# Part 2 buffers reworked: residual staged in `y`, division into `scaled`, output stored per group from a free `score` slot, type loads halved

A Trainium2 kernel in raw Bass, reviewed for correctness before it was run.

## The reference

~~~python
import numpy as np
import jax
import jax.numpy as jnp
def _softmax(x, axis=-1):
    return jax.nn.softmax(x, axis=axis)
def _gelu(x):
    return jax.nn.gelu(x, approximate=True)
def _silu(x):
    return jax.nn.silu(x)
def _sigmoid(x):
    return jax.nn.sigmoid(x)
def _layernorm(x, axis=-1, eps=1e-05):
    m = jnp.mean(x, axis=axis, keepdims=True)
    v = jnp.var(x, axis=axis, keepdims=True)
    return (x - m) / jnp.sqrt(v + eps)
def _scatter_add(tgt, idx, src, axis=0):
    return tgt.at[idx].add(src)
def _segment_sum(src, seg, n):
    return jax.ops.segment_sum(src, seg, n)
kernel_name = 'mk_adj_resnorm_d4_adj_r2_911a40'
def setup_inputs(seed: int=0):
    np.random.seed(seed)
    _w = jnp.asarray
    def _rec_inputs():
        import jax
        import jax.numpy as jnp
        _gk = jax.random.key(seed)
        x = -0.0002928 + 1 * jax.random.normal(jax.random.fold_in(_gk, 1), (64, 128, 128), jnp.float32)
        _a = jax.random.bernoulli(jax.random.fold_in(_gk, 2), 0.0625, (64, 128, 128))
        adj = _a.astype(jnp.int32)
        return (x, adj)
    x, adj = _rec_inputs()
    def _L0_gnn_setup():
        import jax, jax.numpy as jnp
        import numpy as np
        OUT = 128
        NUM_LAYERS = 3
        def _gru_cell(inp, h, w_ih, w_hh, b_ih, b_hh):
            gi = inp @ w_ih.T + b_ih
            gh = h @ w_hh.T + b_hh
            i_r, i_z, i_n = jnp.split(gi, 3, axis=-1)
            h_r, h_z, h_n = jnp.split(gh, 3, axis=-1)
            r = jax.nn.sigmoid(i_r + h_r)
            z = jax.nn.sigmoid(i_z + h_z)
            n = jnp.tanh(i_n + r * h_n)
            return (1.0 - z) * n + z * h
        key = jax.random.key(seed)
        ks = jax.random.split(key, 8)
        B, N, D = (32, 256, 128)
        x = jax.random.normal(ks[0], (B, N, D), dtype=jnp.float32)
        adj = jax.random.randint(ks[1], (B, N, N), 0, 2, dtype=jnp.int32)
        s = 1.0 / np.sqrt(OUT)
        weight = jax.random.uniform(ks[2], (NUM_LAYERS, OUT, OUT), jnp.float32, -s, s)
        w_ih = jax.random.uniform(ks[3], (3 * OUT, OUT), jnp.float32, -s, s)
        w_hh = jax.random.uniform(ks[4], (3 * OUT, OUT), jnp.float32, -s, s)
        b_ih = jax.random.uniform(ks[5], (3 * OUT,), jnp.float32, -s, s)
        b_hh = jax.random.uniform(ks[6], (3 * OUT,), jnp.float32, -s, s)
        return {'x': x, 'adj': adj, 'weight': weight, 'w_ih': w_ih, 'w_hh': w_hh, 'b_ih': b_ih, 'b_hh': b_hh}
    _L0_gnn_all = _L0_gnn_setup()
    _L0_gnn_in = {k: v for k, v in _L0_gnn_all.items() if k in ('weight', 'w_ih', 'w_hh', 'b_ih', 'b_hh')}
    del _L0_gnn_all
    def _L1_gnn_setup():
        import jax, jax.numpy as jnp
        import numpy as np
        NEG_INF = -9000000000000000.0
        ALPHA = 0.2
        key = jax.random.key(seed)
        k1, k2, k3, k4 = jax.random.split(key, 4)
        B, N, C_IN, C_OUT, H = (8, 1024, 128, 128, 4)
        node_feats = jax.random.normal(k1, (B, N, C_IN), dtype=jnp.float32)
        adj_matrix = jax.random.randint(k2, (B, N, N), 0, 2, dtype=jnp.int32)
        eye = jnp.eye(N, dtype=jnp.int32)[None]
        adj_matrix = jnp.maximum(adj_matrix, eye)
        W = jax.random.normal(k3, (C_OUT, C_IN), dtype=jnp.float32) * (1.414 / np.sqrt(C_IN))
        b = jnp.zeros((C_OUT,), dtype=jnp.float32)
        a = jax.random.normal(k4, (H, 2 * (C_OUT // H)), dtype=jnp.float32) * 0.1
        return {'node_feats': node_feats, 'adj_matrix': adj_matrix, 'W': W, 'b': b, 'a': a}
    _L1_gnn_all = _L1_gnn_setup()
    _L1_gnn_in = {k: v for k, v in _L1_gnn_all.items() if k in ('W', 'b', 'a')}
    del _L1_gnn_all
    def _L2_gnn_setup():
        import jax, jax.numpy as jnp
        import numpy as np
        NEG_INF = -9000000000000000.0
        LEAKY_SLOPE = 0.2
        key = jax.random.key(seed)
        k1, k2, k3, k4, k5, k6 = jax.random.split(key, 6)
        B, N, D = (256, 200, 128)
        hidden = jax.random.normal(k1, (B, N, D), dtype=jnp.float32)
        adj = jax.random.randint(k2, (B, N, N), 0, 5, dtype=jnp.int32)
        a0 = jax.random.normal(k3, (D,), dtype=jnp.float32)
        a1 = jax.random.normal(k4, (D,), dtype=jnp.float32)
        a2 = jax.random.normal(k5, (D,), dtype=jnp.float32)
        a3 = jax.random.normal(k6, (D,), dtype=jnp.float32)
        return {'hidden': hidden, 'adj': adj, 'a0': a0, 'a1': a1, 'a2': a2, 'a3': a3}
    _L2_gnn_all = _L2_gnn_setup()
    _L2_gnn_in = {k: v for k, v in _L2_gnn_all.items() if k in ('a0', 'a1', 'a2', 'a3')}
    del _L2_gnn_all
    def _L3_gnn_setup():
        import jax, jax.numpy as jnp
        import numpy as np
        B, S, DIN, DOUT = (8, 1024, 128, 128)
        ALPHA = 0.2
        NEG = -9000000000000000.0
        key = jax.random.key(seed)
        k1, k2, k3, k4 = jax.random.split(key, 4)
        x = jax.random.normal(k1, (B, S, DIN), dtype=jnp.float32)
        adj = jax.random.randint(k2, (B, S, S), 0, 2, dtype=jnp.int32)
        limW = float(np.sqrt(6.0 / (DIN + DOUT)))
        lima = float(np.sqrt(6.0 / (2 * DOUT + 1)))
        W = jax.random.uniform(k3, (DOUT, DIN), jnp.float32, -limW, limW)
        a = jax.random.uniform(k4, (1, 2 * DOUT), jnp.float32, -lima, lima)
        return {'x': x, 'adj': adj, 'W': W, 'a': a}
    _L3_gnn_all = _L3_gnn_setup()
    _L3_gnn_in = {k: v for k, v in _L3_gnn_all.items() if k in ('W', 'a')}
    del _L3_gnn_all
    return {'x': x, 'adj': adj, 'L0_gnn_weight': _L0_gnn_in['weight'], 'L0_gnn_w_ih': _L0_gnn_in['w_ih'], 'L0_gnn_w_hh': _L0_gnn_in['w_hh'], 'L0_gnn_b_ih': _L0_gnn_in['b_ih'], 'L0_gnn_b_hh': _L0_gnn_in['b_hh'], 'L1_gnn_W': _L1_gnn_in['W'], 'L1_gnn_b': _L1_gnn_in['b'], 'L1_gnn_a': _L1_gnn_in['a'], 'L2_gnn_a0': _L2_gnn_in['a0'], 'L2_gnn_a1': _L2_gnn_in['a1'], 'L2_gnn_a2': _L2_gnn_in['a2'], 'L2_gnn_a3': _L2_gnn_in['a3'], 'L3_gnn_W': _L3_gnn_in['W'], 'L3_gnn_a': _L3_gnn_in['a']}
def reference(x, adj, L0_gnn_weight, L0_gnn_w_ih, L0_gnn_w_hh, L0_gnn_b_ih, L0_gnn_b_hh, L1_gnn_W, L1_gnn_b, L1_gnn_a, L2_gnn_a0, L2_gnn_a1, L2_gnn_a2, L2_gnn_a3, L3_gnn_W, L3_gnn_a):
    import jax
    import jax.numpy as jnp
    def _L0_gnn_ref(x, adj, weight, w_ih, w_hh, b_ih, b_hh):
        import jax, jax.numpy as jnp
        import numpy as np
        OUT = 128
        NUM_LAYERS = 3
        def _gru_cell(inp, h, w_ih, w_hh, b_ih, b_hh):
            gi = inp @ w_ih.T + b_ih
            gh = h @ w_hh.T + b_hh
            i_r, i_z, i_n = jnp.split(gi, 3, axis=-1)
            h_r, h_z, h_n = jnp.split(gh, 3, axis=-1)
            r = jax.nn.sigmoid(i_r + h_r)
            z = jax.nn.sigmoid(i_z + h_z)
            n = jnp.tanh(i_n + r * h_n)
            return (1.0 - z) * n + z * h
        A = (adj != 0).astype(x.dtype)
        h = x
        L = weight.shape[0]
        for i in range(L):
            m = jnp.einsum('bnd,de->bne', h, weight[i])
            aggr = jnp.einsum('bst,bsd->btd', A, m)
            h = _gru_cell(aggr, h, w_ih, w_hh, b_ih, b_hh)
        return h
    def _L1_gnn_ref(node_feats, adj_matrix, W, b, a):
        import jax, jax.numpy as jnp
        import numpy as np
        NEG_INF = -9000000000000000.0
        ALPHA = 0.2
        B, N, _ = node_feats.shape
        H, two_c = a.shape
        c = two_c // 2
        f = (jnp.einsum('bni,oi->bno', node_feats, W) + b).reshape(B, N, H, c)
        a_src, a_dst = (a[:, :c], a[:, c:])
        s_src = jnp.einsum('bnhc,hc->bnh', f, a_src)
        s_dst = jnp.einsum('bnhc,hc->bnh', f, a_dst)
        logits = jax.nn.leaky_relu(s_src[:, :, None, :] + s_dst[:, None, :, :], ALPHA)
        logits = jnp.where(adj_matrix[..., None] == 1, logits, NEG_INF)
        probs = jax.nn.softmax(logits, axis=2)
        out = jnp.einsum('bijh,bjhc->bihc', probs, f)
        return out.reshape(B, N, H * c)
    def _L2_gnn_ref(hidden, adj, a0, a1, a2, a3):
        import jax, jax.numpy as jnp
        import numpy as np
        NEG_INF = -9000000000000000.0
        LEAKY_SLOPE = 0.2
        def edge_score(a):
            s = jnp.einsum('bid,bjd->bij', hidden * a, hidden)
            return jax.nn.leaky_relu(s, LEAKY_SLOPE)
        e0, e1, e2, e3 = (edge_score(a0), edge_score(a1), edge_score(a2), edge_score(a3))
        alpha = jnp.where(adj == 1, e0, NEG_INF)
        alpha = jnp.where(adj == 2, e1, alpha)
        alpha = jnp.where(adj == 3, e2, alpha)
        alpha = jnp.where(adj == 4, e3, alpha)
        alpha = jax.nn.softmax(alpha, axis=-1)
        return jnp.matmul(alpha, hidden)
    def _L3_gnn_ref(x, adj, W, a):
        import jax, jax.numpy as jnp
        import numpy as np
        B, S, DIN, DOUT = (8, 1024, 128, 128)
        ALPHA = 0.2
        NEG = -9000000000000000.0
        h = jnp.einsum('bsf,of->bso', x, W)
        a1 = a[0, :DOUT]
        a2 = a[0, DOUT:]
        f_i = h @ a1
        f_j = h @ a2
        e = f_i[:, :, None] + f_j[:, None, :]
        e = jnp.where(e >= 0, e, ALPHA * e)
        att = jnp.where(adj > 0, e, NEG)
        att = jax.nn.softmax(att, axis=2)
        h_prime = jnp.einsum('bij,bjo->bio', att, h)
        return h_prime
    x = _layernorm(x + _L0_gnn_ref(x, adj, L0_gnn_weight, L0_gnn_w_ih, L0_gnn_w_hh, L0_gnn_b_ih, L0_gnn_b_hh), axis=-1)
    x = _layernorm(x + _L1_gnn_ref(x, adj, L1_gnn_W, L1_gnn_b, L1_gnn_a), axis=-1)
    x = _layernorm(x + _L2_gnn_ref(x, adj, L2_gnn_a0, L2_gnn_a1, L2_gnn_a2, L2_gnn_a3), axis=-1)
    x = _layernorm(x + _L3_gnn_ref(x, adj, L3_gnn_W, L3_gnn_a), axis=-1)
    return x
_drawn_inputs = setup_inputs
def setup_inputs(seed=0):
    import zlib
    import numpy as np
    out = dict(_drawn_inputs(seed))
    spreads = {'L1_gnn_b': (0.0, 0.1)}
    factors = {}
    for name, (base, spread) in spreads.items():
        noise = np.random.default_rng([zlib.crc32(name.encode()), seed]).standard_normal(out[name].shape)
        drawn = base * np.exp(spread * noise) if base else spread * noise
        out[name] = jnp.asarray(drawn.astype(out[name].dtype))
    for name, factor in factors.items():
        out[name] = (out[name] * factor).astype(out[name].dtype)
    return out
~~~

## The kernel before

This version passed the check below.

Parts that the change does not touch are left out, as marked.

~~~python
from contextlib import ExitStack
import concourse.bass as bass
from concourse import mybir
F32 = mybir.dt.float32
F32R = mybir.dt.float32r
BF16 = mybir.dt.bfloat16
I32 = mybir.dt.int32
ALU = mybir.AluOpType
ACT = mybir.ActivationFunctionType
AX = mybir.AxisListType
P = 128
G = 4
W = G * P
EPS = 1e-5
SLOPE = 0.2
BIG = 2.0 ** 100
XS = (0, 1)
ZS = (0, 1, 2, 3)
NZ = len(ZS)
def at(it, per, k):
    return it * per + k
def at_z(it, per, k, Z):
    return it * (per * NZ) + (k * NZ + Z + 1)
def program(nc, x, adj, ggnn_w, w_ih, w_hh, b_ih, b_hh, gat_w, gat_b, gat_a, edge_a, one_w, one_a, out):
    B, N, D = x.shape
    L = ggnn_w.shape[0]
    H = gat_a.shape[0]
    C = D // H
    K = len(edge_a)
    PAIRS = B // (2 * G)
    SETS = B // (NZ * G)
    U = H + 2
    UE, UO = H, H + 1
    LOW = 32
    R = LOW + 2 * H
    assert N == P and D == P and B % (NZ * G) == 0 and K == 4 and H == 4 and L == 3
    with ExitStack() as ctx:
        def sb(name, shape, dt=F32):
            return ctx.enter_context(nc.sbuf_tensor(name, shape, dt))
        def sem(name):
            return ctx.enter_context(nc.semaphore(name))
        def sems(name):
            return [sem(f"{name}_{g}") for g in "ab"]
        ctx.enter_context(nc.allow_non_contiguous_dma(reason="small columns of biases and vectors"))
        bank = [ctx.enter_context(nc.psum_tensor(f"bank_{g}", [P, 4, W], F32)) for g in "ab"]
        def zbank(Z):
            return bank[Z // 2][:, 2 * (Z % 2):2 * (Z % 2) + 2, :]
        blocks = ([w_ih[P * i:P * i + P, :] for i in range(3)] + [w_hh[P * i:P * i + P, :] for i in range(3)]
                  + [ggnn_w[i] for i in range(L)] + [gat_w, one_w])
        I_IH, I_HH, I_W, I_GAT, I_ONE = 0, 3, 6, 6 + L, 7 + L
        NW = len(blocks)
        N_RAW = NW + 2 + 2 * H + 1 + 1 + K
# ... lines 53 to 64 left out
        a_src = sb("a_src", [P, 1])
        a_dst = sb("a_dst", [P, 1])
        gat_b_c = sb("gat_b_c", [P, 1])
        one_a_c = sb("one_a_c", [P, 2])
        edge_a_c = sb("edge_a_c", [P, K])
        v_gat = sb("v_gat", [P, R])
        v_one = sb("v_one", [P, R])
        sel_1 = sb("sel_1", [R, 2 * H])
        sel = sb("sel", [R, 2 * H, P], F32R)
        c_raw = sb("c_raw", [P, 2 * H])
        c_head = sb("c_head", [P, H])
        c_head_s = sb("c_head_s", [P, H])
        b_row = sb("b_row", [P, P])
        eps = sb("eps", [P, G])
        minus_half = sb("minus_half", [P, G])
        tick = sb("tick", [P, 1])
        y_all = sb("y_all", [P, B * D])
        typ_in = sb("typ_in", [P, NZ, W], I32)
        mask = sb("mask", [P, NZ, K + 1, W], BF16)
        stats = sb("stats", [P, NZ, 4, G, 6])
        mv = sb("mv", [P, NZ, 4, G, 2])
        ve = sb("ve", [P, NZ, 4, G])
        rstd = sb("rstd", [P, NZ, 4, G])
        nmr = sb("nmr", [P, NZ, 4, G])
        top = sb("top", [P, NZ, U, G])
        rden = sb("rden", [P, NZ, 3, H * G])
        adj_in = typ_in[:, 0:2, :]
        with ExitStack() as making:
            def sb_0(name, shape, dt=F32):
                return making.enter_context(nc.sbuf_tensor(name, shape, dt))
            w_raw = sb_0("w_raw", [P, NW, P])
# ... lines 96 to 99 left out
            b_diag = sb_0("b_diag", [P, P])
            ones = sb_0("ones", [P, P])
        with ExitStack() as part_1:
            def sb_1(name, shape, dt=F32):
                return part_1.enter_context(nc.sbuf_tensor(name, shape, dt))
# ... lines 105 to 119 left out
            nz_g = sb_1("nz_g", [P, 2, W])
            zh = sb_1("zh", [P, 2, W])
            rn = sb_1("rn", [P, 2, W])
            npre = sb_1("npre", [P, 2, W])
            n_g = sb_1("n_g", [P, 2, W])
            nzn = sb_1("nzn", [P, 2, W])
        x13 = sb("x13", [P, NZ, W])
        x2 = sb("x2", [P, NZ, G, P + 1])
        x_t = sb("x_t", [P, NZ, W])
        y = sb("y", [P, NZ, W])
        fv = sb("fv", [P, NZ, G * H * (C + 1)])
        rows = sb("rows", [R, NZ, W], F32R)
        scaled = sb("scaled", [P, NZ, W])
        score = sb("score", [P, NZ, H, W])
        prob_t = sb("prob_t", [P, NZ, H, W])
        xs_t = prob_t
        def f1(Z, g, h):
            return fv[:, Z, (g * H + h) * (C + 1):(g * H + h + 1) * (C + 1)]
        def f3(Z, g):
            return fv[:, Z, g * (P + 1):(g + 1) * (P + 1)]
        raw_in = sem("raw_in")
        const_pool = sem("const_pool")
        const_dve = sem("const_dve")
        const_pe = sem("const_pe")
        const_act = sem("const_act")
        chain_sem = sem("chain_sem")
        x_loaded = sem("x_loaded")
        adj_loaded = sem("adj_loaded")
        resid_loaded = sem("resid_loaded")
        edges_ready = sems("edges_ready")
        xtr_ready = sems("xtr_ready")
# ... lines 151 to 170 left out
        y_stored = sems("y_stored")
        typ_loaded = sem("typ_loaded")
        masks_ready = sem("masks_ready")
        stats_ready = sem("stats_ready")
# ... lines 175 to 177 left out
        nmr_ready = sem("nmr_ready")
        x_normed = sem("x_normed")
        x1b_ready = sem("x1b_ready")
        xt_ready = sem("xt_ready")
# ... lines 182 to 195 left out
        sub_ready = sem("sub_ready")
        p_ready = sem("p_ready")
        pt_ready = sem("pt_ready")
        pt_copied = sem("pt_copied")
        o_ready = sem("o_ready")
        rden_ready = sem("rden_ready")
        o_scaled = sem("o_scaled")
        y_ready = sem("y_ready")
        out_stored = sem("out_stored")
        def g4(ap):
            return ap.rearrange("p (g n) -> p g n", g=G)
        def cols(g):
            return slice(g * P, (g + 1) * P)
        def y1_at(it, X):
            return y_all[:, bass.ds(it * (2 * W) + X * W, W)]
        def y2_at(it, Z):
            return y_all[:, bass.ds(it * (NZ * W) + Z * W, W)]
        def y2_graph(it, Z, g):
            return y_all[:, bass.ds(it * (NZ * W) + Z * W + g * P, P)]
        def graphs(dram, it, n):
            return dram[bass.ds(it * n, n), :, :].rearrange("b n d -> n b d")
        def tiles(tile):
            return tile.rearrange("p x (g n) -> p (x g) n", g=G)
        def slots(steps):
            return [(X, l) for l in steps for X in XS]
        def part_1_turns(engine, turn):
            turn(0, 0, 0, None, (1, 0))
            turn(1, 0, 0, (0, 0, 0), None)
            with engine.Fori(1, PAIRS) as nxt:
                it = nxt - 1
                before = (1, 0, it)
                for X, l in slots(range(1, L)):
# ... lines 228 to 239 left out
        def _(sp):
            for i, w in enumerate(blocks):
                sp.dma_start(w_raw[:, i, :], w).then_inc(raw_in, 16)
            sp.dma_start(b_ih_c[:, :], b_ih.rearrange("(g o) -> o g", g=3)).then_inc(raw_in, 16)
            sp.dma_start(b_hh_c[:, :], b_hh.rearrange("(g o) -> o g", g=3)).then_inc(raw_in, 16)
            for h in range(H):
                head = slice(h * C, (h + 1) * C)
                sp.dma_start(a_src[head, :], gat_a[h, 0:C].rearrange("(c o) -> c o", o=1)).then_inc(raw_in, 16)
                sp.dma_start(a_dst[head, :], gat_a[h, C:2 * C].rearrange("(c o) -> c o", o=1)).then_inc(raw_in, 16)
            sp.dma_start(gat_b_c[:, :], gat_b.rearrange("(c o) -> c o", o=1)).then_inc(raw_in, 16)
            sp.dma_start(one_a_c[:, :], one_a.rearrange("a (s c) -> c (a s)", s=2)).then_inc(raw_in, 16)
            for k in range(K):
                sp.dma_start(edge_a_c[:, k:k + 1], edge_a[k].rearrange("(c o) -> c o", o=1)).then_inc(raw_in, 16)
            def load_pair(it):
                sp.dma_start(tiles(x_in[:, :, :]), graphs(x, it, 2 * G)).then_inc(x_loaded, 16)
                sp.dma_start(tiles(adj_in), graphs(adj, it, 2 * G)).then_inc(adj_loaded, 16)
                sp.dma_start(y_all[:, bass.ds(it * (2 * W), 2 * W)].rearrange("p (b d) -> p b d", d=D),
                             graphs(x, it, 2 * G)).then_inc(resid_loaded, 16)
            load_pair(0)
            with sp.Fori(1, PAIRS) as it:
                for X in XS:
                    sp.wait_ge(xtr_ready[X], it)
                    sp.wait_ge(hn_lo_ready[X], at(it - 1, L, 1))
                    sp.wait_ge(edges_ready[X], it)
                sp.wait_ge(resid_loaded, at(it - 1, 16, 16))
                load_pair(it)
            for X in XS:
                sp.wait_ge(edges_ready[X], PAIRS)
            sp.dma_start(tiles(typ_in[:, :, :]), graphs(adj, 0, NZ * G)).then_inc(typ_loaded, 16)
            def store_set(it):
                sp.dma_start(graphs(out, it, NZ * G),
                             y_all[:, bass.ds(it * (NZ * W), NZ * W)].rearrange("p (b d) -> p b d", d=D)
                             ).then_inc(out_stored, 16)
            with sp.Fori(1, SETS) as it:
                sp.wait_ge(masks_ready, at(it - 1, NZ, NZ))
                sp.dma_start(tiles(typ_in[:, :, :]), graphs(adj, it, NZ * G)).then_inc(typ_loaded, 16)
                sp.wait_ge(x_normed, at(it - 1, 4 * NZ, 4 * NZ))
                store_set(it - 1)
            sp.wait_ge(x_normed, SETS * 4 * NZ)
            store_set(SETS - 1)
            sp.wait_ge(out_stored, 16 * SETS)
        @block.gpsimd
        def _(pool):
            nc.gpsimd.memset(ident[:, :], 1.0).then_inc(const_pool, 1)
            pool.wait_ge(const_pool, 1)
            nc.gpsimd.affine_select(out=ident[:, :], in_=ident[:, :], compare_op=ALU.is_equal, fill=0.0,
                                    base=0, pattern=[[-1, P]], channel_multiplier=1).then_inc(const_pool, 1)
            nc.gpsimd.memset(eps[:, :], EPS)
            nc.gpsimd.memset(minus_half[:, :], -0.5).then_inc(const_pool, 1)
            with pool.Fori(0, PAIRS) as it:
                for X, l in slots(range(L)):
                    pool.wait_ge(z_ready[X], at(it, L, l + 1))
                    if l == 0:
                        pool.wait_ge(xt_hi_ready[X], at(it, 1, 1))
                    else:
                        pool.wait_ge(h_new[X], at(it, L, l))
                    old = x_t1 if l == 0 else h_t
                    nc.gpsimd.tensor_tensor(zh[:, X, :], z_g[:, X, :], old[:, X, :],
                                            ALU.mult).then_inc(zh_ready[X], 1)
            def inverse_deviation(it, k):
                for Z in ZS:
                    pool.wait_ge(mv_ready, at_z(it, 4, k, Z))
                    nc.gpsimd.tensor_tensor(ve[:, Z, k, :], mv[:, Z, k, :, 1], eps[:, :], ALU.add).then_inc(ve_ready, 1)
                    pool.wait_ge(ve_ready, at_z(it, 4, k, Z))
                    nc.gpsimd.tensor_tensor(rstd[:, Z, k, :], ve[:, Z, k, :], minus_half[:, :],
                                            ALU.pow).then_inc(rstd_ready, 1)
            def subtract_top(it, u):
                for Z in ZS:
                    s = g4(score[:, Z, u % H, :])
                    pool.wait_ge(top_ready, at_z(it, U, u, Z))
                    nc.gpsimd.tensor_tensor(s, s, top[:, Z, u, :].unsqueeze(2).to_broadcast([P, G, P]),
                                            ALU.subtract).then_inc(sub_ready, 1)
            def add_residual(it, n, res):
                for Z in ZS:
                    pool.wait_ge(o_scaled, at_z(it, 3, n, Z))
                    nc.gpsimd.tensor_tensor(g4(y[:, Z, :]), g4(y[:, Z, :]), res(Z), ALU.add).then_inc(y_ready, 1)
            with pool.Fori(0, SETS) as it:
                inverse_deviation(it, 0)
                for Z in ZS:
                    pool.wait_ge(x_normed, at_z(it, 4, 0, Z))
                    nc.gpsimd.tensor_tensor(g4(y2_at(it, Z)), g4(x13[:, Z, :]),
                                            b_row[:, :].unsqueeze(1).to_broadcast([P, G, P]),
                                            ALU.add).then_inc(x1b_ready, 1)
                for h in range(H):
                    subtract_top(it, h)
                pool.wait_ge(x1b_ready, at_z(it, 1, 0, NZ - 1))
                add_residual(it, 0, lambda Z: g4(y2_at(it, Z)))
                inverse_deviation(it, 1)
                subtract_top(it, UE)
                add_residual(it, 1, lambda Z: x2[:, Z, :, 0:P])
                inverse_deviation(it, 2)
                subtract_top(it, UO)
                add_residual(it, 2, lambda Z: g4(x13[:, Z, :]))
                inverse_deviation(it, 3)
        @block.scalar
        def _(act):
            act.wait_ge(const_pe, 1)
            for i in range(NW):
                dst = {I_GAT: gat_w_t, I_ONE: one_w_t}.get(i)
                nc.scalar.copy(w_t[:, i, :] if dst is None else dst[:, :],
                               bank[i // 8][:, (i % 8) // 2, cols(i % 2)]).then_inc(const_act, 1)
            def copy_x_t(X, it):
                act.wait_ge(xtr_ready[X], at(it, 1, 1))
                nc.scalar.copy(x_t1[:, X, :], bank[X][:, 3, :])
                nc.scalar.copy(xt_hi[:, X, :], bank[X][:, 3, :]).then_inc(xt_hi_ready[X], 1)
            def turn(X, l, it, before, x_next):
                if before:
# ... lines 347 to 353 left out
                if X is not None:
                    if l == 0:
                        act.wait_ge(x_loaded, at(it, 16, 16))
                        nc.scalar.copy(hn_hi[:, X, :], x_in[:, X, :]).then_inc(hn_hi_ready[X], 1)
                    else:
                        act.wait_ge(tr_ready[X], at(it, L, l))
                        nc.scalar.copy(hn_hi[:, X, :], bank[X][:, 3, :]).then_inc(hn_hi_ready[X], 1)
                if before:
                    act.wait_ge(npre_ready[Y], at(jt, L, m + 1))
# ... lines 363 to 366 left out
                if X is not None:
                    act.wait_ge(q_ready[X], at(it, L, l + 1))
                    nc.scalar.copy(q_hi[:, X, :], bank[X][:, 2, :]).then_inc(q_hi_ready[X], 1)
                if before and m + 1 < L:
                    act.wait_ge(h_new[Y], at(jt, L, m + 1))
                    nc.scalar.copy(h_hi[:, Y, :], h_t[:, Y, :]).then_inc(h_hi_ready[Y], 1)
                if x_next:
                    copy_x_t(*x_next)
            act.wait_ge(const_dve, 2)
            copy_x_t(0, 0)
            part_1_turns(act, turn)
            act.wait_ge(const_dve, 7)
            def normalise(it, k, write):
                for Z in ZS:
                    act.wait_ge(nmr_ready, at_z(it, 4, k, Z))
                    for g in range(G):
                        src = y2_graph(it, Z, g) if k == 0 else y[:, Z, cols(g)]
                        last = nc.scalar.activation(write(Z, g), src, ACT.Identity, bias=nmr[:, Z, k, g:g + 1],
                                                    scale=rstd[:, Z, k, g:g + 1])
                    last.then_inc(x_normed, 1)
            def copy_xt(it, n):
                for Z in ZS:
                    act.wait_ge(xt_ready, at_z(it, 3, n, Z))
                    nc.scalar.copy(x_t[:, Z, :], zbank(Z)[:, 0, :]).then_inc(xt_copied, 1)
            def high_rows(it, n):
                for Z in ZS:
                    act.wait_ge(rows_ready, at_z(it, 2, n, Z))
                    nc.scalar.copy(rows[:, Z, :], zbank(Z)[0:R, 1, :]).then_inc(rows_hi_ready, 1)
            def scale_score(it, u, n, src, bias):
                for Z in ZS:
                    if n is not None:
# ... lines 398 to 400 left out
                    if u:
                        act.wait_ge(v_ready, at_z(it, U, u - 1, Z))
                    nc.scalar.activation(scaled[:, Z, :], src(Z), ACT.Identity, bias=bias,
                                         scale=SLOPE).then_inc(t_ready, 1)
            def exponential(it, u):
                for Z in ZS:
                    act.wait_ge(sub_ready, at_z(it, U, u, Z))
                    nc.scalar.activation(score[:, Z, u % H, :], score[:, Z, u % H, :], ACT.Exp).then_inc(p_ready, 1)
            def copy_pt(it, u, b):
                for Z in ZS:
                    act.wait_ge(pt_ready, at_z(it, U, u, Z))
                    nc.scalar.copy(prob_t[:, Z, u % H, :], zbank(Z)[:, b, :]).then_inc(pt_copied, 1)
            with act.Fori(0, SETS) as it:
                normalise(it, 0, lambda Z, g: x13[:, Z, cols(g)])
                copy_xt(it, 0)
                for Z in ZS:
                    act.wait_ge(f_ready, at_z(it, 2, 0, Z))
                    nc.scalar.copy(fv[:, Z, :].rearrange("p (h c) -> p h c", c=C + 1)[:, :, 0:C],
                                   zbank(Z)[:, 0, :].rearrange("p (h c) -> p h c", c=C)).then_inc(f_copied, 1)
                high_rows(it, 0)
                for h in range(H):
                    scale_score(it, h, h, lambda Z: zbank(Z)[:, h % 2, :], c_head_s[:, h:h + 1])
                    if h:
                        exponential(it, h - 1)
                        copy_pt(it, h - 1, (h - 1) % 2)
                exponential(it, H - 1)
                copy_pt(it, H - 1, (H - 1) % 2)
                normalise(it, 1, lambda Z, g: x2[:, Z, g, 0:P])
                for Z in ZS:
                    act.wait_ge(xt_ready, at_z(it, 3, 1, Z))
                    nc.scalar.copy(x_t[:, Z, :], zbank(Z)[:, 0, :]).then_inc(xt_copied, 1)
                    act.wait_ge(xt_copied, at_z(it, 3, 1, Z))
                    for k in range(K):
                        last = nc.scalar.mul(xs_t[:, Z, k, :], x_t[:, Z, :], edge_a_c[:, k:k + 1])
                    last.then_inc(xs_ready, 1)
                for Z in ZS:
                    act.wait_ge(e_ready, at_z(it, K, 0, Z))
                    nc.scalar.copy(score[:, Z, UE % H, :], zbank(Z)[:, 0, :]).then_inc(e_copied, 1)
                scale_score(it, UE, None, lambda Z: score[:, Z, UE % H, :], 0.0)
                exponential(it, UE)
                copy_pt(it, UE, 0)
                normalise(it, 2, lambda Z, g: x13[:, Z, cols(g)])
                copy_xt(it, 2)
                for Z in ZS:
                    act.wait_ge(f_ready, at_z(it, 2, 1, Z))
                    nc.scalar.copy(fv[:, Z, 0:G * (P + 1)].rearrange("p (g n) -> p g n", g=G)[:, :, 0:P],
                                   g4(zbank(Z)[:, 0, :])).then_inc(f_copied, 1)
                high_rows(it, 1)
                scale_score(it, UO, H, lambda Z: zbank(Z)[:, 0, :], 0.0)
                exponential(it, UO)
                copy_pt(it, UO, 0)
                normalise(it, 3, lambda Z, g: y2_graph(it, Z, g))
        @block.vector
        def _(dve):
            V = nc.vector
            V.memset(ones[:, :], 1.0)
            V.memset(one_wide[:, :], 0.0)
            V.memset(a_wide[:, :], 0.0).then_inc(const_dve, 1)
            dve.wait_ge(const_dve, 1)
            dve.wait_ge(raw_in, 16 * N_RAW)
            dve.wait_ge(const_pool, 3)
            dve_step = [0]
            def chain(ins):
                dve_step[0] += 1
                ins.then_inc(chain_sem, 1)
                dve.wait_ge(chain_sem, dve_step[0])
            chain(V.tensor_tensor(b_gate[:, :], b_ih_c[:, :], b_hh_c[:, :], ALU.add))
            V.tensor_scalar(nb_z[:, :], b_gate[:, 1:2], -1.0, None, ALU.mult).then_inc(const_dve, 1)
            for twice in (0, LOW):
                for h in range(H):
                    head = slice(h * C, (h + 1) * C)
# ... lines 472 to 475 left out
            V.tensor_scalar(b_diag[:, :], ident[:, :], gat_b_c[:, 0:1], None, ALU.mult)
            chain(V.tensor_tensor(sel_1[:, :], ident[0:R, 0:2 * H], ident[0:R, LOW:R], ALU.add))
            for r in range(2 * H):
                V.tensor_copy(sel[:, r, :], sel_1[:, r:r + 1].to_broadcast([R, P]))
            V.tensor_scalar(big_ident[:, :], ident[:, :], BIG, None, ALU.mult).then_inc(const_dve, 1)
            dve.wait_ge(const_act, NW)
            for g in range(3):
                chain(V.tensor_copy(hw_hi[:, cols(g)], w_t[:, I_HH + g, :]))
                chain(V.tensor_tensor(hw_lo[:, cols(g)], w_t[:, I_HH + g, :], hw_hi[:, cols(g)].bitcast(F32), ALU.subtract))
            dve.wait_ge(const_pe, 2)
            for l in range(L):
# ... lines 487 to 491 left out
            chain(V.tensor_copy(c_raw[:, :], bank[1][:, 2, 0:2 * H]))
            chain(V.tensor_tensor(c_head[:, :], c_raw[:, 0:H], c_raw[:, H:2 * H], ALU.add))
            V.tensor_scalar(c_head_s[:, :], c_head[:, :], SLOPE, None, ALU.mult).then_inc(const_dve, 4)
            def low_x_t(X, it):
# ... lines 496 to 498 left out
            def store_y(X, it):
                dve.wait_ge(resid_loaded, at(it, 16, 16))
                dve.wait_ge(tr_ready[X], at(it, L, L))
                V.tensor_tensor(y1_at(it, X), bank[X][:, 2, :], y1_at(it, X), ALU.add).then_inc(y_stored[X], 1)
            def turn(X, l, it, before, x_next):
                if before:
                    Y, m, jt = before
                    dve.wait_ge(r_ready[Y], at(jt, L, m + 1))
                    V.scalar_tensor_tensor(out=rn[:, Y, :], in0=bank[Y][:, 3, :], scalar=b_hh_c[:, 2:3],
                                           in1=r_g[:, Y, :], op0=ALU.add, op1=ALU.mult).then_inc(rn_ready[Y], 1)
                    dve.wait_ge(rn_ready[Y], at(jt, L, m + 1))
                    dve.wait_ge(gates_ready[Y], at(jt, 3 * L, 3 * m + 2))
                    V.tensor_tensor(npre[:, Y, :], bank[Y][:, 2, :], rn[:, Y, :], ALU.add).then_inc(npre_ready[Y], 1)
                if X is not None:
                    if l == 0:
# ... lines 514 to 530 left out
                if before:
                    dve.wait_ge(nzn_ready[Y], at(jt, L, m + 1))
                    dve.wait_ge(zh_ready[Y], at(jt, L, m + 1))
                    V.tensor_tensor(h_t[:, Y, :], nzn[:, Y, :], zh[:, Y, :], ALU.add).then_inc(h_new[Y], 1)
                    if m + 1 < L:
                        dve.wait_ge(h_hi_ready[Y], at(jt, L - 1, m + 1))
# ... lines 537 to 541 left out
            part_1_turns(dve, turn)
            for X in XS:
                store_y(X, PAIRS - 1)
            for Z in ZS:
                V.memset(x2[:, Z, :, P:P + 1], 1.0)
            def statistics(it, k):
                for Z in ZS:
                    if k:
                        dve.wait_ge(y_ready, at_z(it, 3, k - 1, Z))
                    for g in range(G):
                        src = y2_graph(it, Z, g) if k == 0 else y[:, Z, cols(g)]
                        last = V.bn_stats(stats[:, Z, k, g, :], src)
                    last.then_inc(stats_ready, 1)
            def aggregate(it, k):
                dve.wait_ge(stats_ready, at_z(it, 4, k, NZ - 1))
                V.memset(tick[:, :], 0.0)
                for Z in ZS:
                    for g in range(G):
                        last = V.bn_aggr(mv[:, Z, k, g, :], stats[:, Z, k, g, :])
                    last.then_inc(mv_ready, 1)
            def shift(it, k):
                for Z in ZS:
                    dve.wait_ge(rstd_ready, at_z(it, 4, k, Z))
                    V.scalar_tensor_tensor(out=nmr[:, Z, k, :], in0=mv[:, Z, k, :, 0], scalar=-1.0, in1=rstd[:, Z, k, :],
                                           op0=ALU.mult, op1=ALU.mult).then_inc(nmr_ready, 1)
            def low_rows(it, n):
                for Z in ZS:
                    dve.wait_ge(rows_hi_ready, at_z(it, 2, n, Z))
                    V.tensor_tensor(rows[LOW:R, Z, :], zbank(Z)[LOW:R, 1, :], rows[LOW:R, Z, :].bitcast(F32),
                                    ALU.subtract).then_inc(rows_lo_ready, 1)
            def leaky(it, u, src, const):
                for Z in ZS:
                    dve.wait_ge(t_ready, at_z(it, U, u, Z))
                    V.scalar_tensor_tensor(out=score[:, Z, u % H, :], in0=src(Z), scalar=const, in1=scaled[:, Z, :],
                                           op0=ALU.add, op1=ALU.max).then_inc(v_ready, 1)
            def maxima(it, u):
                for Z in ZS:
                    dve.wait_ge(v_ready, at_z(it, U, u, Z))
                    V.tensor_reduce(top[:, Z, u, :], g4(score[:, Z, u % H, :]), AX.X, ALU.max).then_inc(top_ready, 1)
            def divide(it, n, heads):
                c = D // heads
                for Z in ZS:
                    o = zbank(Z)[:, :, 0:2 * heads * (c + 1)].rearrange("p b (m c) -> p b m c", c=c + 1)
                    inverse = rden[:, Z, n, 0:G * heads].rearrange("p (b m) -> p b m", b=2)
                    dve.wait_ge(o_ready, at_z(it, 3, n, Z))
                    V.reciprocal(inverse, o[:, :, :, c]).then_inc(rden_ready, 1)
                    dve.wait_ge(rden_ready, at_z(it, 3, n, Z))
                    V.tensor_tensor(y[:, Z, :].rearrange("p (b m c) -> p b m c", b=2, c=c), o[:, :, :, 0:c],
                                    inverse.unsqueeze(3).to_broadcast([P, 2, 2 * heads, c]),
                                    ALU.mult).then_inc(o_scaled, 1)
            with dve.Fori(0, SETS) as it:
                statistics(it, 0)
                aggregate(it, 0)
                dve.wait_ge(typ_loaded, at(it, 16, 16))
                for Z in ZS:
                    for k in range(K):
                        V.tensor_scalar(mask[:, Z, k, :], typ_in[:, Z, :], float(k + 1), 1.0, ALU.is_equal, ALU.subtract)
                    V.tensor_scalar(mask[:, Z, K, :], typ_in[:, Z, :], 0.0, 1.0, ALU.is_gt,
                                    ALU.subtract).then_inc(masks_ready, 1)
                    if Z == 0:
                        shift(it, 0)
                for Z in ZS:
                    V.memset(fv[:, Z, :].rearrange("p (h c) -> p h c", c=C + 1)[:, :, C:C + 1], 1.0)
                low_rows(it, 0)
                for h in range(H):
                    leaky(it, h, lambda Z: zbank(Z)[:, h % 2, :], c_head[:, h:h + 1])
                    maxima(it, h)
                divide(it, 0, H)
                statistics(it, 1)
                aggregate(it, 1)
                shift(it, 1)
                for k in range(1, K):
                    for Z in ZS:
                        dve.wait_ge(e_ready, at_z(it, K, k, Z))
                        if k == 1:
                            dve.wait_ge(e_copied, at_z(it, 1, 0, Z))
                        else:
                            dve.wait_ge(e_joined, at_z(it, K - 1, k - 2, Z))
                        V.tensor_tensor(score[:, Z, UE % H, :], zbank(Z)[:, k % 2, :], score[:, Z, UE % H, :],
                                        ALU.max).then_inc(e_joined, 1)
                leaky(it, UE, lambda Z: score[:, Z, UE % H, :], 0.0)
                maxima(it, UE)
                divide(it, 1, 1)
# ... lines 625 to 629 left out
                low_rows(it, 1)
                leaky(it, UO, lambda Z: zbank(Z)[:, 0, :], 0.0)
                maxima(it, UO)
                divide(it, 2, 1)
# ... lines 634 to 637 left out
        def _(pe):
# ... lines 639 to 642 left out
            for i in range(NW):
                last = tr(bank[i // 8][:, (i % 8) // 2, cols(i % 2)], w_raw[:, i, :], ident[:, :])
            last.then_inc(const_pe, 1)
            pe.wait_ge(const_act, NW)
# ... lines 647 to 652 left out
            mm(bank[1][:, 2, 0:R], b_wide[:, :], a_wide[:, :], start=True, stop=True)
            mm(bank[1][:, 3, 0:P], ones[:, :], b_diag[:, :], start=True, stop=True).then_inc(const_pe, 1)
            pe.wait_ge(const_dve, 7)
            def product(dst, w_hi, w_lo, m_hi, m_lo, start, stop):
                mm(dst, w_hi, m_hi, start=start, stop=False)
                mm(dst, w_lo, m_hi, start=False, stop=False)
                return mm(dst, w_hi, m_lo, start=False, stop=stop)
            def transpose_group(dst, src):
                for g in range(G):
                    last = tr(dst[:, cols(g)], src[:, cols(g)], ident[:, :])
                return last
            def transpose_result(X, it):
                pe.wait_ge(h_new[X], at(it, L, L))
# ... lines 666 to 671 left out
            def turn(X, l, it, before, x_next):
                if X is None:
                    return
                RB, ZB, IN, HN = (bank[X][:, b, :] for b in range(4))
                next_pair = l == 0 and not isinstance(it, int)
# ... lines 677 to 686 left out
                for g, dst in ((0, RB), (1, ZB)):
                    product(dst, hw_hi[:, cols(g)], hw_lo[:, cols(g)], hh[:, X, :], hl[:, X, :], True, False)
                pe.wait_ge(hn_lo_ready[X], at(it, L, l + 1))
                if l == 0:
# ... lines 691 to 693 left out
                for g in range(G):
                    mm(IN[:, cols(g)], hn_hi[:, X, cols(g)], edges[:, X, cols(g)], start=True, stop=False)
                    last = mm(IN[:, cols(g)], hn_lo[:, X, cols(g)], edges[:, X, cols(g)], start=False, stop=True)
                last.then_inc(q_ready[X], 1)
                product(HN, hw_hi[:, cols(2)], hw_lo[:, cols(2)], hh[:, X, :], hl[:, X, :], True, True)
                if x_next:
                    transpose_input(*x_next, first=isinstance(x_next[1], int))
                pe.wait_ge(q_lo_ready[X], at(it, L, l + 1))
                for g, dst, start in ((0, RB, False), (2, IN, True), (1, ZB, False)):
                    product(dst, cw_hi[:, l, cols(g)], cw_lo[:, l, cols(g)], q_hi[:, X, :], q_lo[:, X, :],
                            start, True).then_inc(gates_ready[X], 1)
            transpose_input(0, 0, first=True)
# ... lines 706 to 708 left out
            def transpose_x(it, n, src):
                for Z in ZS:
                    pe.wait_ge(x_normed, at_z(it, 4, n, Z))
                    for g in range(G):
                        last = tr(zbank(Z)[:, 0, cols(g)], src(Z, g), ident[:, :])
                    last.then_inc(xt_ready, 1)
            def values_and_rows(it, n, w, v):
                for Z in ZS:
                    pe.wait_ge(xt_copied, at_z(it, 3, 2 * n, Z))
                    for g in range(G):
                        last = mm(zbank(Z)[:, 0, cols(g)], x_t[:, Z, cols(g)], w, start=True, stop=True)
                    last.then_inc(f_ready, 1)
                    mm(zbank(Z)[0:R, 1, :], v, x_t[:, Z, :], start=True, stop=True).then_inc(rows_ready, 1)
            def gat_scores(it, Z, b, m, src, dst):
# ... lines 723 to 725 left out
                for g in range(G):
                    last = mm(out_b[:, cols(g)], rows[:, Z, cols(g)], sel[:, src, :], start=False, stop=(g == G - 1))
                last.then_inc(u_ready, 1)
            def transpose_p(it, u, b):
                for Z in ZS:
                    pe.wait_ge(p_ready, at_z(it, U, u, Z))
                    transpose_group(zbank(Z)[:, b, :], score[:, Z, u % H, :]).then_inc(pt_ready, 1)
            with pe.Fori(0, SETS) as it:
                transpose_x(it, 0, lambda Z, g: x13[:, Z, cols(g)])
                values_and_rows(it, 0, gat_w_t[:, :], v_gat[:, :])
                for h in range(H):
# ... lines 737 to 747 left out
                for Z in ZS:
                    pe.wait_ge(pt_copied, at_z(it, U, H - 1, Z))
                    for g in range(G):
                        for h in range(H):
                            m = ((g % 2) * H + h) * (C + 1)
                            last = mm(zbank(Z)[:, g // 2, m:m + C + 1], prob_t[:, Z, h, cols(g)], f1(Z, g, h),
                                      start=True, stop=True)
                    last.then_inc(o_ready, 1)
# ... lines 756 to 791 left out
_INS = ['x', 'adj', 'L0_gnn_weight', 'L0_gnn_w_ih', 'L0_gnn_w_hh', 'L0_gnn_b_ih', 'L0_gnn_b_hh', 'L1_gnn_W',
        'L1_gnn_b', 'L1_gnn_a', 'L2_gnn_a0', 'L2_gnn_a1', 'L2_gnn_a2', 'L2_gnn_a3', 'L3_gnn_W', 'L3_gnn_a']
def kernel(**inputs):
# ... lines 795 to 799 left out
    for name in _INS:
        a = np.ascontiguousarray(inputs[name])
        arrays[f"in_{name}"] = a
        aps[name] = nc.dram_tensor(f"in_{name}", a.shape, mybir.dt.from_np(a.dtype), kind="ExternalInput").ap()
    out = nc.dram_tensor("out_x", inputs["x"].shape, F32, kind="ExternalOutput").ap()
# ... lines 805 to 811 left out
~~~

## The change

In part 2, `y_all` becomes read-only. The first residual plus bias now lives in `y`, `divide` writes its quotient into the idle `scaled` buffer, and the last normalisation writes into slot 2 of `score`, named `x4`. Each group of four graphs can then be stored as soon as it is normalised, instead of one large store per set. A seeded `out_stored` semaphore guards reuse of the slot, and the type matrices arrive in two halves.

~~~diff
--- before.py
+++ after.py
@@ -76,9 +76,9 @@
         c_head_s = sb("c_head_s", [P, H])
         b_row = sb("b_row", [P, P])
         eps = sb("eps", [P, G])
         minus_half = sb("minus_half", [P, G])
-        tick = sb("tick", [P, 1])
+        tick = sb("tick", [P, 2])
         y_all = sb("y_all", [P, B * D])
         typ_in = sb("typ_in", [P, NZ, W], I32)
         mask = sb("mask", [P, NZ, K + 1, W], BF16)
         stats = sb("stats", [P, NZ, 4, G, 6])
@@ -131,8 +131,9 @@
         rows = sb("rows", [R, NZ, W], F32R)
         scaled = sb("scaled", [P, NZ, W])
         score = sb("score", [P, NZ, H, W])
         prob_t = sb("prob_t", [P, NZ, H, W])
+        x4 = score[:, :, 2, :]
         xs_t = prob_t
         def f1(Z, g, h):
             return fv[:, Z, (g * H + h) * (C + 1):(g * H + h + 1) * (C + 1)]
         def f3(Z, g):
@@ -207,10 +208,8 @@
         def cols(g):
             return slice(g * P, (g + 1) * P)
         def y1_at(it, X):
             return y_all[:, bass.ds(it * (2 * W) + X * W, W)]
-        def y2_at(it, Z):
-            return y_all[:, bass.ds(it * (NZ * W) + Z * W, W)]
         def y2_graph(it, Z, g):
             return y_all[:, bass.ds(it * (NZ * W) + Z * W + g * P, P)]
         def graphs(dram, it, n):
             return dram[bass.ds(it * n, n), :, :].rearrange("b n d -> n b d")
@@ -264,21 +263,27 @@
                 sp.wait_ge(resid_loaded, at(it - 1, 16, 16))
                 load_pair(it)
             for X in XS:
                 sp.wait_ge(edges_ready[X], PAIRS)
-            sp.dma_start(tiles(typ_in[:, :, :]), graphs(adj, 0, NZ * G)).then_inc(typ_loaded, 16)
-            def store_set(it):
-                sp.dma_start(graphs(out, it, NZ * G),
-                             y_all[:, bass.ds(it * (NZ * W), NZ * W)].rearrange("p (b d) -> p b d", d=D)
-                             ).then_inc(out_stored, 16)
+            def load_types(it):
+                for half in range(2):
+                    sp.dma_start(tiles(typ_in[:, 2 * half:2 * half + 2, :]),
+                                 adj[bass.ds(it * (NZ * G) + half * (2 * G), 2 * G), :, :].rearrange("b n d -> n b d")
+                                 ).then_inc(typ_loaded, 16)
+            load_types(0)
+            def store_group(it, Z):
+                sp.dma_start(out[bass.ds(it * (NZ * G) + Z * G, G), :, :].rearrange("b n d -> n b d"),
+                             g4(x4[:, Z, :])).then_inc(out_stored, 16)
             with sp.Fori(1, SETS) as it:
                 sp.wait_ge(masks_ready, at(it - 1, NZ, NZ))
-                sp.dma_start(tiles(typ_in[:, :, :]), graphs(adj, it, NZ * G)).then_inc(typ_loaded, 16)
-                sp.wait_ge(x_normed, at(it - 1, 4 * NZ, 4 * NZ))
-                store_set(it - 1)
-            sp.wait_ge(x_normed, SETS * 4 * NZ)
-            store_set(SETS - 1)
-            sp.wait_ge(out_stored, 16 * SETS)
+                load_types(it)
+                for Z in ZS:
+                    sp.wait_ge(x_normed, at_z(it - 1, 4, 3, Z))
+                    store_group(it - 1, Z)
+            for Z in ZS:
+                sp.wait_ge(x_normed, at_z(SETS - 1, 4, 3, Z))
+                store_group(SETS - 1, Z)
+            sp.wait_ge(out_stored, 16 * NZ * (SETS + 1))
         @block.gpsimd
         def _(pool):
             nc.gpsimd.memset(ident[:, :], 1.0).then_inc(const_pool, 1)
             pool.wait_ge(const_pool, 1)
@@ -311,20 +316,20 @@
                                             ALU.subtract).then_inc(sub_ready, 1)
             def add_residual(it, n, res):
                 for Z in ZS:
                     pool.wait_ge(o_scaled, at_z(it, 3, n, Z))
-                    nc.gpsimd.tensor_tensor(g4(y[:, Z, :]), g4(y[:, Z, :]), res(Z), ALU.add).then_inc(y_ready, 1)
+                    nc.gpsimd.tensor_tensor(g4(y[:, Z, :]), g4(scaled[:, Z, :]), res(Z), ALU.add).then_inc(y_ready, 1)
             with pool.Fori(0, SETS) as it:
                 inverse_deviation(it, 0)
                 for Z in ZS:
                     pool.wait_ge(x_normed, at_z(it, 4, 0, Z))
-                    nc.gpsimd.tensor_tensor(g4(y2_at(it, Z)), g4(x13[:, Z, :]),
+                    nc.gpsimd.tensor_tensor(g4(y[:, Z, :]), g4(x13[:, Z, :]),
                                             b_row[:, :].unsqueeze(1).to_broadcast([P, G, P]),
                                             ALU.add).then_inc(x1b_ready, 1)
                 for h in range(H):
                     subtract_top(it, h)
                 pool.wait_ge(x1b_ready, at_z(it, 1, 0, NZ - 1))
-                add_residual(it, 0, lambda Z: g4(y2_at(it, Z)))
+                add_residual(it, 0, lambda Z: g4(y[:, Z, :]))
                 inverse_deviation(it, 1)
                 subtract_top(it, UE)
                 add_residual(it, 1, lambda Z: x2[:, Z, :, 0:P])
                 inverse_deviation(it, 2)
@@ -378,8 +383,10 @@
             act.wait_ge(const_dve, 7)
             def normalise(it, k, write):
                 for Z in ZS:
                     act.wait_ge(nmr_ready, at_z(it, 4, k, Z))
+                    if k == 0:
+                        nc.scalar.copy(tick[:, 0:1], minus_half[:, 0:1])
                     for g in range(G):
                         src = y2_graph(it, Z, g) if k == 0 else y[:, Z, cols(g)]
                         last = nc.scalar.activation(write(Z, g), src, ACT.Identity, bias=nmr[:, Z, k, g:g + 1],
                                                     scale=rstd[:, Z, k, g:g + 1])
@@ -448,13 +455,13 @@
                 high_rows(it, 1)
                 scale_score(it, UO, H, lambda Z: zbank(Z)[:, 0, :], 0.0)
                 exponential(it, UO)
                 copy_pt(it, UO, 0)
-                normalise(it, 3, lambda Z, g: y2_graph(it, Z, g))
+                normalise(it, 3, lambda Z, g: x4[:, Z, cols(g)])
         @block.vector
         def _(dve):
             V = nc.vector
-            V.memset(ones[:, :], 1.0)
+            V.memset(ones[:, :], 1.0).then_inc(out_stored, 16 * NZ)
             V.memset(one_wide[:, :], 0.0)
             V.memset(a_wide[:, :], 0.0).then_inc(const_dve, 1)
             dve.wait_ge(const_dve, 1)
             dve.wait_ge(raw_in, 16 * N_RAW)
@@ -553,9 +560,9 @@
                         last = V.bn_stats(stats[:, Z, k, g, :], src)
                     last.then_inc(stats_ready, 1)
             def aggregate(it, k):
                 dve.wait_ge(stats_ready, at_z(it, 4, k, NZ - 1))
-                V.memset(tick[:, :], 0.0)
+                V.memset(tick[:, 1:2], 0.0)
                 for Z in ZS:
                     for g in range(G):
                         last = V.bn_aggr(mv[:, Z, k, g, :], stats[:, Z, k, g, :])
                     last.then_inc(mv_ready, 1)
@@ -585,15 +592,15 @@
                     inverse = rden[:, Z, n, 0:G * heads].rearrange("p (b m) -> p b m", b=2)
                     dve.wait_ge(o_ready, at_z(it, 3, n, Z))
                     V.reciprocal(inverse, o[:, :, :, c]).then_inc(rden_ready, 1)
                     dve.wait_ge(rden_ready, at_z(it, 3, n, Z))
-                    V.tensor_tensor(y[:, Z, :].rearrange("p (b m c) -> p b m c", b=2, c=c), o[:, :, :, 0:c],
+                    V.tensor_tensor(scaled[:, Z, :].rearrange("p (b m c) -> p b m c", b=2, c=c), o[:, :, :, 0:c],
                                     inverse.unsqueeze(3).to_broadcast([P, 2, 2 * heads, c]),
                                     ALU.mult).then_inc(o_scaled, 1)
             with dve.Fori(0, SETS) as it:
                 statistics(it, 0)
                 aggregate(it, 0)
-                dve.wait_ge(typ_loaded, at(it, 16, 16))
+                dve.wait_ge(typ_loaded, at(it, 32, 32))
                 for Z in ZS:
                     for k in range(K):
                         V.tensor_scalar(mask[:, Z, k, :], typ_in[:, Z, :], float(k + 1), 1.0, ALU.is_equal, ALU.subtract)
                     V.tensor_scalar(mask[:, Z, K, :], typ_in[:, Z, :], 0.0, 1.0, ALU.is_gt,
@@ -603,8 +610,10 @@
                 for Z in ZS:
                     V.memset(fv[:, Z, :].rearrange("p (h c) -> p h c", c=C + 1)[:, :, C:C + 1], 1.0)
                 low_rows(it, 0)
                 for h in range(H):
+                    if h == 2:
+                        dve.wait_ge(out_stored, at(it, 16 * NZ, 16 * NZ))
                     leaky(it, h, lambda Z: zbank(Z)[:, h % 2, :], c_head[:, h:h + 1])
                     maxima(it, h)
                 divide(it, 0, H)
                 statistics(it, 1)
~~~

## The check

The check is the build for the chip, then a run in the instruction-level simulator with its race detector on. The run must end, and the outputs must be finite and agree with the reference within bounds. The ways it can end:

A. it passes
B. a data race: two accesses to the same memory (SBUF, PSUM or DRAM) that nothing orders, a PSUM bank conflict among them
C. a semaphore race: a wait that different increments can meet, or an increment or clear that is not ordered with a wait and can change what the wait sees
D. deadlock or hang: instructions wait on each other for ever, whether the build finds the cycle, the simulator stops, or the run times out
E. NaN or inf turns up in an output or on the way
F. wrong values: finite, but they differ from the reference by more than the check allows
G. a read of memory that was never written or still holds another tile's data, or an access out of bounds
H. the build refuses the kernel: no space, an operand or instruction that the hardware rules do not allow, or a check of the builder such as low-precision accumulation
I. the chip stops the program with an error

## The review, before the run

**`x4` = `score[:, :, 2, :]`.** Units UE=4 and UO=5 map to slots 0 and 1 (`u % H`), so slot 2 belongs to head 2 alone. Head 2's last reader is the PE transpose. ACT waits for it in `copy_pt(it, 2, ...)`, well before `normalise(it, 3, ...)` writes `x4`. SP stores group Z after `at_z(it-1, 4, 3, Z)` = 16(it-1)+13+Z, which is exactly the increment of that group's last activation. The next writer of the slot is `leaky(it, 2)`, behind `dve.wait_ge(out_stored, at(it, 16 * NZ, 16 * NZ))`.

**`out_stored` counts.** The `ones` memset adds 64 and each set adds 4×16.
- Trip 0 waits for 64, met by the seed alone. Trip 1 waits for 128, trip 3 for 256.
- With SETS=4 the final wait is 64·5 = 320, which equals everything added.
- Stores of set `it` need `x_normed` of that set, which lies behind the DVE wait of that set. A later store therefore cannot fill an earlier wait.
- The seed precedes every DMA increment through DVE order and the `nmr_ready`/`x_normed` chain.

**Deadlock.** SP issues `load_types(it)` before it waits on set it-1's results. Set it-1's stores need nothing from set `it`, so no cycle exists.

**`scaled`, now shared.** ACT writes it in `scale_score`, DVE reads it in `leaky` and writes it in `divide`, and Pool reads it in `add_residual`. Of the users of `scaled`, `scale_score` waits directly only for DVE's `leaky`, by `v_ready` of u-1, and for none of them at u=0, so Pool's read needs another edge. That edge is `y_ready` → `statistics` → `mv_ready` → `rstd_ready` → `nmr_ready` → ACT's `normalise`. It precedes `scale_score` for UE, for UO and for unit 0 of the next set. DVE's write after its own `leaky` read is in order, and `maxima` waits on `v_ready` in between.

**`y`.** Pool writes x1+b after `x_normed(it, 0, Z)`. ACT's `normalise(it-1, 3)` reads come earlier on the same engine, and DVE's `statistics(it-1, 3)` reads feed that normalisation. Pool's reread in `add_residual(it, 0, ...)` follows `x1b_ready` of the last Z. Later writes follow `o_scaled`, which depends on ACT work after the previous normalisation read `y`.

**Earlier first write of `y`.** Its memory can overlap part 1 tensors. `x_normed(0, 0)` follows DVE's final `store_y`, hence PE's last transposes, Pool's last `zh` and all of ACT's part 1. Safe.

**`typ_in`.** Two DMAs of 16 match `at(it, 32, 32)`. Reloading waits for all NZ masks of the previous set.

**`y_all`.** It is only read in part 2, after DVE's writes.

**Shapes.** `g4(x4[:, Z, :])` is [128, 4, 128], matching four graphs rearranged to `n b d`. `divide` covers 2·2·heads·c = 512 columns for heads 4 and 1, so `scaled` is filled completely. Arithmetic is unchanged.

**`tick`.** ACT uses column 0 and DVE column 1, so the engines never share bytes. `minus_half` is initialised: DVE waits `const_pool` 3 before `const_dve` reaches the 7 that ACT awaits. ACT rewrites column 0 once per Z with only its own program order between writes. Nothing reads it, and in-order writes on one engine should not count as a race.

**Least trust.** `V.memset(ones[:, :], 1.0).then_inc(out_stored, 16 * NZ)` puts an engine increment on a DMA semaphore. The Trainium skill's "DMA: Bandwidth & Descriptors" advises dedicating a semaphore to DMA and having it at zero on first DMA use. A strict build or detector rule could object here. The arithmetic and ordering hold, and `const_dve` already takes an engine increment of 4. The repeated ACT write to `tick` comes second.

A 77%, B 8%, C 6%, D 2%, E 1%, F 2%, G 1%, H 3%, I 0%.

Forecast: A

## The result

The version failed with a data race.

~~~text
RaceCondition: Single-core race (core 0)
WRITE(tick) without proper synchronization with prior op WRITE(tick) which is Activation instruction #364, but this WRITE is only synchronized with Activation instructions through #363.
Prior Instruction I-743 : ACT TensorCopy wait:S[nmr_ready]>=R[Activation_tmp_740] out=[dt.float32@tick_set:[[2, 128], [1, 1]]] in=[dt.float32@minus_half_set:[[4, 128], [1, 1]]] 
Current Instruction I-775 : ACT TensorCopy wait:S[nmr_ready]>=R[Activation_tmp_772] out=[dt.float32@tick_set:[[2, 128], [1, 1]]] in=[dt.float32@minus_half_set:[[4, 128], [1, 1]]] 
~~~

## The repair

A later version passed the same check. Against the failing version:

~~~diff
--- before.py
+++ after.py
@@ -71,19 +71,19 @@
         v_one = sb("v_one", [P, R])
         sel_1 = sb("sel_1", [R, 2 * H])
         sel = sb("sel", [R, 2 * H, P], F32R)
         c_raw = sb("c_raw", [P, 2 * H])
         c_head = sb("c_head", [P, H])
         c_head_s = sb("c_head_s", [P, H])
         b_row = sb("b_row", [P, P])
         eps = sb("eps", [P, G])
         minus_half = sb("minus_half", [P, G])
-        tick = sb("tick", [P, 2])
+        tick = sb("tick", [P, 8])
         y_all = sb("y_all", [P, B * D])
         typ_in = sb("typ_in", [P, NZ, W], I32)
         mask = sb("mask", [P, NZ, K + 1, W], BF16)
         stats = sb("stats", [P, NZ, 4, G, 6])
         mv = sb("mv", [P, NZ, 4, G, 2])
         ve = sb("ve", [P, NZ, 4, G])
         rstd = sb("rstd", [P, NZ, 4, G])
         nmr = sb("nmr", [P, NZ, 4, G])
         top = sb("top", [P, NZ, U, G])
@@ -379,19 +379,19 @@
                     copy_x_t(*x_next)
             act.wait_ge(const_dve, 2)
             copy_x_t(0, 0)
             part_1_turns(act, turn)
             act.wait_ge(const_dve, 7)
             def normalise(it, k, write):
                 for Z in ZS:
                     act.wait_ge(nmr_ready, at_z(it, 4, k, Z))
                     if k == 0:
-                        nc.scalar.copy(tick[:, 0:1], minus_half[:, 0:1])
+                        nc.scalar.copy(tick[:, Z:Z + 1], minus_half[:, 0:1])
                     for g in range(G):
                         src = y2_graph(it, Z, g) if k == 0 else y[:, Z, cols(g)]
                         last = nc.scalar.activation(write(Z, g), src, ACT.Identity, bias=nmr[:, Z, k, g:g + 1],
                                                     scale=rstd[:, Z, k, g:g + 1])
                     last.then_inc(x_normed, 1)
             def copy_xt(it, n):
                 for Z in ZS:
                     act.wait_ge(xt_ready, at_z(it, 3, n, Z))
                     nc.scalar.copy(x_t[:, Z, :], zbank(Z)[:, 0, :]).then_inc(xt_copied, 1)
@@ -555,19 +555,19 @@
                 for Z in ZS:
                     if k:
                         dve.wait_ge(y_ready, at_z(it, 3, k - 1, Z))
                     for g in range(G):
                         src = y2_graph(it, Z, g) if k == 0 else y[:, Z, cols(g)]
                         last = V.bn_stats(stats[:, Z, k, g, :], src)
                     last.then_inc(stats_ready, 1)
             def aggregate(it, k):
                 dve.wait_ge(stats_ready, at_z(it, 4, k, NZ - 1))
-                V.memset(tick[:, 1:2], 0.0)
+                V.memset(tick[:, 4:5], 0.0)
                 for Z in ZS:
                     for g in range(G):
                         last = V.bn_aggr(mv[:, Z, k, g, :], stats[:, Z, k, g, :])
                     last.then_inc(mv_ready, 1)
             def shift(it, k):
                 for Z in ZS:
                     dve.wait_ge(rstd_ready, at_z(it, 4, k, Z))
                     V.scalar_tensor_tensor(out=nmr[:, Z, k, :], in0=mv[:, Z, k, :, 0], scalar=-1.0, in1=rstd[:, Z, k, :],
                                            op0=ALU.mult, op1=ALU.mult).then_inc(nmr_ready, 1)
~~~

## Which parts matter

Each of these was run through the same check:

- only the part of the repair at lines 80 to 80 (from `tick = sb("tick", [P, 2])`) of the failing version: failed with a data race, as before
- only the part of the repair at lines 388 to 388 (from `nc.scalar.copy(tick[:, 0:1], minus_half[:, 0:1])`) of the failing version: was refused by the build ("IndexError: slice (Some(2), Some(3), None) for dimension 1 is out of range [0, 2] for [128, 2] /   line 815, in kernel: program(nc, a['x'], a['adj'], a['L0_gnn_weight'], a['L0_gnn_w_ih'], a['L0_gnn_w_hh'], a['L0_gnn_b_ih'], /   line 339, in program: @block.scalar")
- only the part of the repair at lines 564 to 564 (from `V.memset(tick[:, 1:2], 0.0)`) of the failing version: was refused by the build ("IndexError: slice (Some(4), Some(5), None) for dimension 1 is out of range [0, 2] for [128, 2] /   line 815, in kernel: program(nc, a['x'], a['adj'], a['L0_gnn_weight'], a['L0_gnn_w_ih'], a['L0_gnn_w_hh'], a['L0_gnn_b_ih'], /   line 460, in program: @block.vector")
- the repair without its part at lines 80 to 80 (from `tick = sb("tick", [P, 2])`) of the failing version: was refused by the build ("IndexError: slice (Some(2), Some(3), None) for dimension 1 is out of range [0, 2] for [128, 2] /   line 815, in kernel: program(nc, a['x'], a['adj'], a['L0_gnn_weight'], a['L0_gnn_w_ih'], a['L0_gnn_w_hh'], a['L0_gnn_b_ih'], /   line 339, in program: @block.scalar")
- the repair without its part at lines 388 to 388 (from `nc.scalar.copy(tick[:, 0:1], minus_half[:, 0:1])`) of the failing version: failed with a data race, as before
- the repair without its part at lines 564 to 564 (from `V.memset(tick[:, 1:2], 0.0)`) of the failing version: passed the check

## Why

The fault is one line in `normalise`, inside `for Z in ZS`: `nc.scalar.copy(tick[:, 0:1], minus_half[:, 0:1])`. With `k == 0` it runs four times per set, and all four copies write the same bytes, column 0 of `tick`. The message shows that the race detector does not take ACT's program order as ordering these writes; it wants a semaphore edge between them, although both come from the same engine. This need not hold for every engine: PE's `product` writes one PSUM region three times with no wait between, in versions that passed.

The only wait between one copy and the next of the same set is `act.wait_ge(nmr_ready, at_z(it, 4, k, Z))`. Traced backwards:
- `nmr_ready` is raised by DVE's `shift(it, 0)`, which runs through all four Z and waits only for `rstd_ready`.
- `rstd_ready` comes from Pool's `inverse_deviation(it, 0)`, which waits for `mv_ready` and its own `ve_ready`.
- `mv_ready` comes from DVE's `aggregate(it, 0)`.

Nothing on this path waits for an ACT copy of the same set. After the copy for Z = 0, ACT's first increment is `last.then_inc(x_normed, 1)`. Pool's bias add waits for it, but that add stands after `inverse_deviation(it, 0)` in Pool's order, so it feeds no `nmr_ready` of that round. All four `nmr_ready` increments can therefore arrive before the first copy has finished. The copies for Z = 1, 2 and 3 have no edge from the copy before them.

The message says the same: both instructions are `ACT TensorCopy`, both wait on `nmr_ready`, and both write `tick_set` from `minus_half_set`. The later one is synchronised through #363 while the earlier one is #364, exactly one short. Which Z or set the two belong to was not counted out.

DVE's own use of `tick` was never at fault. Each `V.memset` follows `dve.wait_ge(stats_ready, ...)`, and that increment comes from a `bn_stats` issued after the previous memset.

The decisive part of the repair is `nc.scalar.copy(tick[:, Z:Z + 1], minus_half[:, 0:1])`. With it taken out of the repair, the race returned. It gives each Z its own column, so no two copies of one set share bytes. The same column is written again one set later. By then `x_normed` has passed through PE, DVE and Pool to `y_ready`, and DVE's next `shift(it, 0)` follows that, so the next `nmr_ready` carries the order.

`tick = sb("tick", [P, 8])` is needed only so that the columns exist. Alone it raced as before, and without it the build refused the slice. Moving the memset to `tick[:, 4:5]` is not needed: the repair without it passed. In that run DVE's column 1 is also ACT's column for Z = 1. The two are ordered both ways: the memset precedes `mv_ready` and so `nmr_ready`, and the next memset follows `y_ready`.

This removes the unordered writes; it does not hide them from the check. It also corrects no result, since all copies store the same value. The runs do not settle whether the ACT copy is needed at all, as deleting it was not run. The seeded `out_stored`, the halved type loads and the `x4`, `scaled` and `y` reuse are untouched by the repair and passed with it.

## On a chip

No harm on a chip is shown: every copy writes the same -0.5 from `minus_half`, and no printed line reads `tick`, so even overlapping writes would leave the same bytes. This rests on the code. The Trainium skill's "VectorE: DVE Perf Modes" measures stale same-engine reads after a write, for a ScalarE accumulator output too, but says nothing of two writes such as these.

## The review in hindsight

The review found the place and dismissed it: "ACT rewrites column 0 once per Z with only its own program order between writes. Nothing reads it, and in-order writes on one engine should not count as a race." The first sentence is the fault. The rest assumed, citing no line, that the detector accepts program order and ignores bytes that nobody reads.

The code spoke against that. Engines wait on their own increments in several places, there before reading back what they wrote: ACT on `xt_copied` right after raising it, Pool on `ve_ready`, DVE through `chain`. The nearest model was the other writer of `tick`: DVE's memset stands behind `dve.wait_ge(stats_ready, at_z(it, 4, k, NZ - 1))`, an increment DVE raises itself after the previous memset. ACT's rewriting of `scaled`, for every unit but 0, waits for DVE's `v_ready` of the unit before. Asking what `nmr_ready` proves about ACT's previous copy of the same set would have led to DVE and Pool alone.

The tick paragraph checked sharing between the engines, which was sound, but took the missing edge of ACT against itself to be harmless. Least trust went to the seed on `out_stored`, which stayed in the version that passed. The rest of the ordering and counts agreed with that run.

## What to carry to other kernels

When an added instruction writes a scratch cell inside a loop, look for the semaphore edge from its previous write, even if the engine is the same, the value is constant and nothing reads it; the race detector here refused such writes by ACT. Trace the nearest wait backwards and see whether its producer waited for something that the engine in question raised after its previous write. Giving each iteration its own cell removes the conflict where a later round trip already orders the reuse; making the tensor wider without changing the address written does nothing.
